# A change to a kernel

A Trainium2 kernel in raw Bass. Each change is traced through the code before it is run; then its result is given, and at the end why.

## The inputs

From the reference program:

~~~python
kernel_name = 'mk_seq_preln_d1_jaxref_r4_13ca23'
~~~

The reference program's inputs, by name, type and shape:

~~~text
L0_attn_x: float32 [8, 512, 256]
L0_attn_wq: float32 [256, 256]
L0_attn_wk: float32 [256, 256]
L0_attn_wv: float32 [256, 256]
L0_attn_wo: float32 [256, 256]
L0_attn_wg1: float32 [256, 128]
L0_attn_wg2: float32 [128, 256]
L0_attn_norm_w: float32 [256]
L0_ffn_centroids: float32 [8, 256]
L0_ffn_ln_g: float32 [8, 256]
L0_ffn_ln_b: float32 [8, 256]
L0_ffn_w1: float32 [8, 1024, 256]
L0_ffn_b1: float32 [8, 1024]
L0_ffn_w2: float32 [8, 256, 1024]
L0_ffn_b2: float32 [8, 256]
~~~

## The kernel

This version passes the check below. Parts that the changes do not touch are left out, as marked.

~~~python
from contextlib import ExitStack
from collections import namedtuple
import numpy as np
import concourse.bass as bass
from concourse import mybir
ALU = mybir.AluOpType
ACT = mybir.ActivationFunctionType
F32 = mybir.dt.float32
BF16 = mybir.dt.bfloat16
F32R = mybir.dt.float32r
I32 = mybir.dt.int32
U8 = mybir.dt.uint8
AX_X = mybir.AxisListType.X
P = 128
EPS = 1e-5
Step = namedtuple("Step", "half par of")
def before(s, n):
    v = s.par - n
    return Step(s.half + v // s.of, v % s.of, s.of)
def number(s):
    return s.half * s.of + s.par
def need(eng, sem, per, s, k):
    base = per * s.par + k + 1
    if not isinstance(s.half, int):
        eng.wait_ge(sem, s.half * (s.of * per) + base)
    elif s.of * per * s.half + base > 1:
        eng.wait_ge(sem, s.of * per * s.half + base)
# ... lines 28 to 30 left out
def build_program(nc, x, wq, wk, wv, wo, wg1, wg2, norm_w, centroids_t, ln_g, ln_b, w1_t, b1, w2_t, b2, out):
    NSEQ, T, D = x.shape
# ... lines 33 to 35 left out
    TJ = T // P
    DC = D // P
    H = D // P
# ... lines 39 to 44 left out
    LEVELS = 7
# ... lines 46 to 55 left out
    with ctx:
        def sb(name, shape, dt):
            return ctx.enter_context(nc.sbuf_tensor(name, shape, dt))
        def sem(name):
            return ctx.enter_context(nc.semaphore(name))
# ... lines 61 to 65 left out
        arena = sb("arena", [P, ARENA], F32)
# ... lines 67 to 81 left out
        xn_high = lay.take_rounded("xn_high", DC * T)
        xn_low = lay.take_rounded("xn_low", DC * T)
        qk = lay.take(H * T)
        wk_high = lay.take_rounded("wk_high", DC * D)
        wk_low = lay.take_rounded("wk_low", DC * D)
        wk_sb = arena[:, lay.at - DC * D:lay.at]
        wq_high = lay.take_rounded("wq_high", DC * D)
        wq_low = lay.take_rounded("wq_low", DC * D)
        wq_sb = arena[:, lay.at - DC * D:lay.at]
        lay = Layout(W2_ALL, PHASE1_AB)
        wvg_high = lay.take_rounded("wvg_high", DC * 2 * D)
        wvg_low = lay.take_rounded("wvg_low", DC * 2 * D)
        wv_sb = arena[:, lay.at - DC * 2 * D:lay.at].rearrange("p (c n) -> p c n", c=DC)[:, :, 0:D]
        wg1_sb = lay.take(DC * G1)
        wg2_sb = lay.take(D)
        wg1_t = lay.take(DC * P)
        q_raw = lay.take(H * T)
        kq = [lay.take(2 * H * T) for _ in range(2)]
# ... lines 100 to 106 left out
        o_sb = lay.take(TJ * D)
        o_t = lay.take(DC * T)
        x_res = lay.take(TJ * D)
        x1 = lay.take(TJ * D)
# ... lines 111 to 178 left out
        bank_a = [ctx.enter_context(nc.psum_tensor(f"bank_a{i}", [P, 512], F32)) for i in range(2)]
        bank_l = [ctx.enter_context(nc.psum_tensor(f"bank_l{i}", [P, 512], F32)) for i in range(2)]
        bank_b = [ctx.enter_context(nc.psum_tensor(f"bank_b{i}", [P, 512], F32)) for i in range(2)]
        bank_c = [ctx.enter_context(nc.psum_tensor(f"bank_c{i}", [P, 512], F32)) for i in range(2)]
        s_x = [sem(f"x_loaded{i}") for i in range(2)]
        s_xres = sem("xres_loaded")
        s_row_out = sem("rows_stored")
        s_wk = sem("wk_loaded")
        s_wq = sem("wq_loaded")
        s_wvg = sem("wvg_loaded")
# ... lines 189 to 196 stand in the diff
        s_w2 = sem("w2_loaded")
        s_b2 = sem("b2_loaded")
        s_const = sem("constants_ready")
        s_setup = sem("setup_step")
        s_held = sem("wait_held")
        s_wo = sem("wo_scaled")
# ... lines 203 to 213 left out
        s_xnt = sem("xnt_high_ready")
        s_xlo = sem("xnt_low_ready")
        s_kz = sem("kz_done")
        s_k = sem("k_ready")
        s_f = sem("f_ready")
        s_f0 = sem("decay0_ready")
        s_qz = sem("qz_done")
        s_qs = sem("q_sigmoid_ready")
        s_q = sem("q_ready")
        s_vg = sem("v_gate_done")
        s_v = sem("v_ready")
        s_gate = sem("gate_ready")
        s_qk = sem("qk_ready")
        s_tree = sem("decay_tree")
        s_q0 = sem("q0_ready")
        s_dz = sem("diag_summed")
# ... lines 230 to 237 left out
        s_state = sem("state_ready")
        s_o = sem("o_done")
        s_og = sem("o_gated")
        s_on = sem("on_ready")
# ... lines 242 to 244 left out
        s_x1 = sem("x1_ready")
# ... lines 246 to 249 left out
        s_aff = sem("aff_ready")
        s_alpha = sem("alpha_ready")
        s_base = sem("base_ready")
        s_zn = sem("zn_ready")
# ... lines 254 to 274 left out
        def tree(buf, l):
            n = H * T
            at = 0 if l == 0 else 2 * n - (2 * n >> l)
            return buf[:, at:at + (n >> l)]
# ... lines 279 to 285 left out
        def keys(buf, h=None):
            n = PAIRS if h is None else PAIRS // H
            return strided(buf, 0 if h is None else h * n * PAIR, [PAIR, n], [K_ODD - K_EVEN, 2], [1, P])
        def queries(buf):
            return strided(buf, Q_EVEN, [PAIR, PAIRS], [1, 2 * P])
# ... lines 291 to 309 left out
        def vg_half(ap, n):
            return ap.rearrange("p (c n) -> p c n", c=DC)[:, :, n * D:(n + 1) * D]
        def split_chunks(ap):
            return ap.rearrange("p (m two s) -> p m two s", two=2, s=P)
# ... lines 314 to 355 left out
        def _(sp):
            sp.sem_inc(s_row_out, 16)
            sp.dma_start(tiles(x_sb[0]), x_t[0]).then_inc(s_x[0], 16)
            sp.dma_start(wk_sb.rearrange("p (c n) -> p c n", c=DC), wk.rearrange("(c p) n -> p c n", p=P)).then_inc(s_wk, 16)
            sp.dma_start(wq_sb.rearrange("p (c n) -> p c n", c=DC), wq.rearrange("(c p) n -> p c n", p=P)).then_inc(s_wq, 16)
# ... lines 361 to 372 left out
            def step(a, b, c, nxt):
# ... lines 374 to 376 left out
                if nxt is not None and b is not None:
                    need_apart(sp, s_xn, TJ, b, TJ)
                    sp.dma_start(tiles(x_sb[nxt.par]), seq_rows(x_t, nxt)).then_inc(s_x[nxt.par], 16)
# ... lines 380 to 399 left out
        def _(pool):
# ... lines 401 to 416 left out
            def make_masks():
                pool.memset(mask_f, 1.0).then_inc(s_setup, 1)
                for side in range(2):
                    pool.wait_ge(s_setup, made + 1 + side * 2 * LEVELS)
# ... lines 421 to 430 left out
                pool.wait_ge(s_setup, made + 1 + 4 * LEVELS)
                pool.sem_inc(s_mask, 1)
            def norm(n, s):
                need_apart(pool, s_mom[n], TJ, s, TJ)
                pool.tensor_scalar(neg_mean[n][:, :], mom[n][:, :, 0], -1.0, None, ALU.mult).then_inc(s_neg[n], 1)
                pool.tensor_scalar(var_eps[n][:, :], mom[n][:, :, 1], EPS, None, ALU.add).then_inc(s_ve[n], 1)
                need(pool, s_ve[n], 1, s, 1)
                pool.tensor_tensor(rstd[n][:, :], var_eps[n][:, :], minus_half[:, 0:TJ], ALU.pow).then_inc(s_rstd[n], 1)
                need(pool, s_rstd[n], 1, s, 1)
                need(pool, s_neg[n], 1, s, 1)
                pool.tensor_tensor(shift[n][:, :], neg_mean[n][:, :], rstd[n][:, :], ALU.mult).then_inc(s_shift[n], 1)
            def double_norm(s):
                need_apart(pool, s_mom["u"], TJ, s, TJ)
                pool.tensor_scalar(neg_mean["u"][:, :], mom["u"][:, :, 0], -1.0, None, ALU.mult).then_inc(s_neg["u"], 1)
                pool.tensor_scalar(var_eps["u"][:, 0:TJ], mom["u"][:, :, 1], EPS, None, ALU.add).then_inc(s_ve["u"], 1)
                pool.tensor_scalar(var_eps["u"][:, TJ:2 * TJ], mom["u"][:, :, 1], 1.0 + EPS, EPS * EPS, ALU.mult,
                                   ALU.add).then_inc(s_ve["u"], 1)
                need(pool, s_ve["u"], 2, s, 2)
                pool.tensor_tensor(rstd["u"][:, :], var_eps["u"][:, :], minus_half[:, :], ALU.pow).then_inc(s_rstd["u"], 1)
                need(pool, s_rstd["u"], 1, s, 1)
                need(pool, s_neg["u"], 1, s, 1)
                pool.tensor_tensor(shift["u"][:, :].rearrange("p (two j) -> p two j", two=2),
                                   neg_mean["u"][:, :].unsqueeze(1).broadcast_to([P, 2, TJ]),
                                   rstd["u"][:, :].rearrange("p (two j) -> p two j", two=2), ALU.mult).then_inc(s_shift["u"], 1)
                pool.tensor_scalar(base_scale[:, :], rstd["u"][:, 0:TJ], 1.0, None, ALU.add).then_inc(s_bscale, 1)
            def step(a, b, c, nxt):
# ... lines 457 to 490 stand in the diff
            pool.wait_ge(s_aff, NSEQ + 1)
            made += 1 + 4 * LEVELS
            own(pool.iota(iota_r, pattern=[[1, P]], base=0, channel_multiplier=0, allow_small_or_imprecise_dtypes=True))
            own(pool.memset(not_below, 0.0))
            own(pool.affine_select(out=not_below, in_=not_below, compare_op=ALU.is_gt, fill=-1.0, base=0,
                                   pattern=[[1, P]], channel_multiplier=-1))
            pool.sem_inc(s_const, 1)
            pool.wait_ge(s_hot, 1)
            pool.tensor_tensor(hot[:, :, 2, :], hot[:, :, 0, :], iota_t[:, 0:NT].unsqueeze(2).broadcast_to(wide),
                               ALU.mult).then_inc(s_hot_t, 1)
            pool.wait_ge(s_row_out, 16 * NSEQ + 16)
            pool.wait_ge(s_idx, 3)
            def gather(t):
                p = t.par
                need(pool, s_yo, 1, before(t, SLOTS), 1)
# ... lines 506 to 509 left out
            def scatter(t):
                p = t.par
                if not isinstance(t.half, int) or t.half > 0:
                    pool.wait_ge(s_out[p], t.half * 16)
# ... lines 514 to 520 left out
            def turn(t):
                if exists(before(t, -SLOTS)):
                    gather(before(t, -SLOTS))
# ... lines 524 to 528 left out
        def _(act):
            start_at_one(act, [s_mix, s_xn, s_f, s_on, s_xnt, s_k, s_qs, s_v, s_gate, s_kt, s_ont, s_x1t, s_alpha, s_zn, s_base, s_xl, s_hr])
            act.dma_start(wg1_sb.rearrange("p (c n) -> p c n", c=DC), wg1.rearrange("(c p) n -> p c n", p=P)).then_inc(s_wvg, 16)
            act.dma_start(wv_sb, wv.rearrange("(c p) n -> p c n", p=P)).then_inc(s_wvg, 16)
            act.dma_start(wg2_sb, wg2).then_inc(s_wvg, 16)
            def copy(dst, src):
                return act.activation(dst, src, ACT.Copy)
            def mix(b, l, h):
                need(act, s_lev, H * LEVELS, b, H * (l - 1) + h + 1 if l > 0 else 0)
                if l == 0:
                    need(act, s_k, H, b, h + 1)
                for odd in range(2):
                    if l > 0:
                        need(act, s_up, 2 * H * LEVELS, b, 2 * (H * (l - 1) + h) + odd + 1)
                    copy(mixed_to(k_mix[l % 2], h, l, odd), mixed_from(kq[b.par], h, l, odd)).then_inc(s_mix, 1)
            def normed(n, dst, src, s, j, done):
                act.activation(dst, tiles(src)[:, j], ACT.Identity, bias=shift[n][:, j:j + 1],
                               scale=rstd[n][:, j:j + 1]).then_inc(done, 1)
            def x_norm(a):
                need(act, s_shift["x"], 1, a, 1)
                need(act, s_tp, DC, a, 0)
                for j in range(TJ):
                    normed("x", tiles(xn)[:, j], x_sb[a.par], a, j, s_xn)
# ... lines 552 to 558 stand in the diff
                if h == 0:
                    need(act, s_k7, 1, before(a, 2), 1)
                act.activation(keys(kq[a.par], h), split_chunks(bank_a[h][:, :]), ACT.Sigmoid).then_inc(s_k, 1)
            def one_minus_k(a, h):
                if h == 0:
                    need(act, s_up, 2 * H * LEVELS, before(a, 2), 2 * H * LEVELS)
                need(act, s_k, H, a, h + 1)
                act.activation(split_chunks(tree(decay[a.par], 0)[:, h * T:(h + 1) * T]), keys(kq[a.par], h), ACT.Copy,
                               bias=1.0, scale=-1.0).then_inc(s_f, 1)
            def q_sigmoid(a, h):
                need(act, s_qz, H, a, h + 1)
                if h == 0:
                    need(act, s_qk, 1, a, 0)
                    need(act, s_q0, 1, a, 0)
                act.activation(q_raw[:, h * T:(h + 1) * T], bank_a[h][:, :], ACT.Sigmoid).then_inc(s_qs, 1)
            def o_norm(c, j):
                need(act, s_shift["o"], 1, c, 1)
                normed("o", tiles(o_sb)[:, j], o_sb, c, j, s_on)
            def o_copy(c, i):
# ... lines 578 to 580 left out
                copy(o_t[:, i * T:(i + 1) * T], bank_c[i][:, :]).then_inc(s_ont, 1)
            def k_tok_copies(b):
                need(act, s_k7, 1, b, 1)
                need(act, s_kv, 2, b, 0)
                copy(k_tok[:, 0:512], bank_b[0][:, :]).then_inc(s_kt, 1)
                copy(k_tok[:, 512:768], bank_b[1][:, 0:256]).then_inc(s_kt, 1)
            def x1_copies(c):
                need(act, s_affz, 1, c, 0)
                for i in range(DC):
                    need(act, s_t2, DC, c, i + 1)
                    copy(x1_t[:, i * T:(i + 1) * T], bank_c[i][:, :]).then_inc(s_x1t, 1)
            def v_copy(a, j):
                if j == 0:
                    need(act, s_o, 2, before(a, 2), 2)
                need(act, s_vg, TJ, a, j + 1)
                copy(tiles(v_sb[a.par])[:, j], bank_a[j % 2][:, 0:D]).then_inc(s_v, 1)
            def gate_sigmoid(a, j):
                if j == 0:
                    need(act, s_og, 2, before(a, 2), 2)
                need(act, s_vg, TJ, a, j + 1)
                act.activation(tiles(gate[a.par])[:, j], bank_a[j % 2][:, D:2 * D], ACT.Sigmoid).then_inc(s_gate, 1)
# ... lines 602 to 604 left out
            def rows_of(c):
# ... lines 606 to 608 left out
                for j in range(TJ):
                    act.activation(tiles(row_sb, RW)[:, j, 0:D], tiles(x1)[:, j], ACT.Identity,
                                   bias=shift["u"][:, TJ + j:TJ + j + 1],
                                   scale=rstd["u"][:, TJ + j:TJ + j + 1]).then_inc(s_zn, 1)
                    act.activation(tiles(row_sb, RW)[:, j, D:2 * D], tiles(x1)[:, j], ACT.Identity,
                                   bias=shift["u"][:, j:j + 1], scale=base_scale[:, j:j + 1]).then_inc(s_base, 1)
            def step(a, b, c, nxt):
                def of(s, f, *args):
                    if s is not None:
                        f(s, *args)
# ... lines 619 to 628 stand in the diff
                of(b, mix, 3, 0)
                if b is not None:
# ... lines 631 to 663 stand in the diff
                    for j in range(TJ):
# ... lines 665 to 675 stand in the diff
            def gains(t):
                e = act.value_load(expert_of(t), min_val=0, max_val=E - 1)
                need(act, s_zt, 1, t, 1)
                need(act, s_h, 2, before(t, 2), 2)
                for i in range(DC):
                    act.activation(xl_t[t.par % 2][:, i * P:(i + 1) * P], bank_b[0][:, i * P:(i + 1) * P], ACT.Identity,
                                   bias=b_col[:, bass.ds(e * DC + i, 1)], scale=g_col[:, bass.ds(e * DC + i, 1)]).then_inc(s_xl, 1)
            def relu(t):
                need(act, s_ye, 1, t, 0)
                for i in range(2):
                    need(act, s_hb, 2, t, i + 1)
                    w = slice(i * F // 2, (i + 1) * F // 2)
                    act.activation(h_act[:, w], h_sb[:, w], ACT.Relu).then_inc(s_hr, 1)
            def turn(t):
                relu(t)
                if exists(before(t, -2)):
                    gains(before(t, -2))
# ... lines 693 to 697 left out
        def _(pe):
            start_at_one(pe, [s_tp, s_kz, s_qz, s_vg, s_dz, s_lev, s_k7, s_kv, s_o, s_ot, s_y, s_t2, s_affz, s_zt, s_h, s_ye])
            def level(b, l, h):
                buf = kq[b.par]
                if l == 0:
                    need(pe, s_q0, 1, b, 1)
                need(pe, s_mix, 2 * H * LEVELS, b, 2 * (H * l + h + 1))
                need(pe, s_pick, 2 * LEVELS, b, 2 * max(l - 1, 0))
                for m in range(h * PAIRS // H, (h + 1) * PAIRS // H):
                    bank = bank_l[l % 2][:, m * P:(m + 1) * P].rearrange("p (two n h) -> p two n h", two=2, h=2 ** l)
                    ins = pe.matmul(bank, k_mix[l % 2][:, m * P:(m + 1) * P], level_queries(buf, m, l), start=True, stop=True)
                ins.then_inc(s_lev, 1)
            def transposes(a, i):
                need(pe, s_xn, TJ, a, TJ)
                need(pe, s_at0, H, a, 0)
                for j in range(TJ):
                    m = pe.transpose(bank_a[i][:, j * P:(j + 1) * P], tiles(xn)[:, j, i * P:(i + 1) * P], ident[:, :])
                m.then_inc(s_tp, 1)
            def channels(high, low, h, bank, i):
                x = slice(i * T, (i + 1) * T)
                w = slice(i * D + h * P, i * D + (h + 1) * P)
                pe.matmul(bank[:, :], high[:, w], xn_high[:, x], start=(i == 0), stop=False)
# ... lines 720 to 727 stand in the diff
            def q_proj(a, h, i):
                need(pe, s_k, H, a, h + 1)
                m = channels(wq_high, wq_low, h, bank_a[h], i)
                if i == DC - 1:
                    m.then_inc(s_qz, 1)
            def gate_weights():
                pe.wait_ge(s_wvg, 48)
                for i in range(DC):
                    m = pe.transpose(bank_b[1][:, i * P:(i + 1) * P], wg1_sb[:, i * P:(i + 1) * P], ident[:, :])
                m.then_inc(s_w1t, 1)
                pe.wait_ge(s_w1tc, 1)
# ... lines 739 to 761 stand in the diff
                need(pe, s_og, 2, b, 0)
                for c in range(TJ - 1):
                    for h in range(H):
                        n = c * H + h
                        m = pe.transpose(bank_b[n // 4][:, n % 4 * P:(n % 4 + 1) * P],
                                         chunk(kq[b.par], h, c, KEY), ident[:, :])
                m.then_inc(s_k7, 1)
            def key_values(b):
                need(pe, s_v, TJ, b, TJ)
                for c in range(TJ - 1):
                    for h in range(H):
# ... lines 773 to 777 left out
                        m = pe.matmul(bank_b[n // 4][:, n % 4 * P:(n % 4 + 1) * P], k_tok[:, n * P:(n + 1) * P],
                                      v_sb[b.par][:, n * P:(n + 1) * P], start=True, stop=True)
                m.then_inc(s_kv, 1)
            def outputs(b, half, between=None):
                need(pe, s_pick, 2 * LEVELS, b, 2 * LEVELS)
                need(pe, s_state, 5, b, 5)
                for c in (2 * half, 2 * half + 1):
                    for h in range(H):
                        dst = bank_b[half][:, c % 2 * D + h * P:c % 2 * D + (h + 1) * P]
                        t0 = h * T + c * P
                        if c > 0:
                            n = (c - 1) * H + h
                            pe.matmul(dst, chunk(kq[b.par], h, c, QUERY), state[:, n * P:(n + 1) * P], start=True, stop=False)
                        m = pe.matmul(dst, attn_t[b.par][:, t0:t0 + P], v_sb[b.par][:, c * D + h * P:c * D + (h + 1) * P],
                                      start=(c == 0), stop=True)
                        if (c % 2, h) == (1, H - 1):
                            m.then_inc(s_o, 1)
# ... lines 795 to 797 left out
            def o_transposes(c, i):
# ... lines 799 to 806 left out
            def out_proj(c, half, j):
                need(pe, s_ont, DC, c, DC)
                for i in range(DC):
                    t0 = i * T + (2 * half + j) * P
                    m = pe.matmul(bank_c[half][:, j * D:(j + 1) * D], o_t[:, t0:t0 + P], wo_sb[:, i * D:(i + 1) * D],
# ... lines 812 to 814 left out
            def x1_transposes(c):
                need(pe, s_x1, 2, c, 2)
                for i in range(DC):
                    for j in range(TJ):
                        m = pe.transpose(bank_c[i][:, j * P:(j + 1) * P], tiles(x1)[:, j, i * P:(i + 1) * P], ident[:, :])
                    m.then_inc(s_t2, 1)
            def affinity(c, n):
# ... lines 822 to 824 left out
                m = pe.matmul(bank_c[0][:, j * E:(j + 1) * E], x1_t[:, i * T + j * P:i * T + (j + 1) * P],
# ... lines 826 to 828 left out
            def step(a, b, c, nxt):
                def of(s, f, *args):
                    if s is not None:
                        f(s, *args)
                if b is not None and isinstance(b.half, int) and number(b) == 0:
                    pe.wait_ge(s_wo, DC)
                    pe.wait_ge(s_small, 64)
                    for i in range(DC):
                        m = pe.matmul(bank_c[0][:, 0:E], ones[:, :], cent_sb[:, i * E:(i + 1) * E], start=(i == 0), stop=(i == DC - 1))
                    m.then_inc(s_csum, 1)
                if c is not None and isinstance(c.half, int) and number(c) == 0:
                    pe.wait_ge(s_cent, 1)
                of(b, level, 0, 0)
# ... lines 842 to 882 stand in the diff
                    of(c, x1_transposes)
                    for n in range(DC * TJ):
# ... lines 885 to 899 stand in the diff
            pe.matmul(bank_a[0][:, 0:WIDE], not_below, onehot, start=True, stop=True)
            pe.matmul(bank_a[1][:, 0:WIDE], ones[:, :], onehot, start=True, stop=True).then_inc(s_rank, 1)
            for g in range(4):
                pe.wait_ge(s_hot, g + 3)
                pe.wait_ge(s_hot_t, 1)
                for t in range(g * NT // 4, (g + 1) * NT // 4):
                    m = pe.matmul(bank_b[1][:, 0:3 * TS], lo_hot[:, t * P:(t + 1) * P], hi_hot[:, t * 3 * TS:(t + 1) * 3 * TS],
                                  start=(t == 0), stop=(t == NT - 1))
            m.then_inc(s_inv, 1)
            def z_transposes(t):
                p = t.par
                pe.wait_ge(s_rows[p], t.half * 16 + 16)
                need(pe, s_xl, DC, t, 0)
                for i in range(DC):
                    m = pe.transpose(bank_b[0][:, i * P:(i + 1) * P], gathered[p][:, i * P:(i + 1) * P], ident[:, :])
                m.then_inc(s_zt, 1)
            def up(t):
                need(pe, s_xl, DC, t, DC)
                pe.wait_ge(s_w1[t.par], t.half * 16 + 16)
                for k in range(FC):
                    if k % 4 == 0:
                        need(pe, s_hb, 2, before(t, 1), k // 4 + 1)
                    for i in range(DC):
                        m = pe.matmul(bank_a[k // 4][:, k % 4 * P:(k % 4 + 1) * P], w1_now[t.par][:, i * F + k * P:i * F + (k + 1) * P],
                                      xl_t[t.par % 2][:, i * P:(i + 1) * P], start=(i == 0), stop=(i == DC - 1))
                    if k % 4 == 3:
                        m.then_inc(s_h, 1)
            def down(t):
                p = t.par % 2
                e = pe.value_load(expert_of(t), min_val=0, max_val=E - 1)
                need(pe, s_yb, 1, before(t, 2), 1)
# ... lines 931 to 949 left out
        def _(dve):
            start_at_one(dve, [*s_stat.values(), *s_mom.values(), s_xlo, s_f0, s_q, s_up, s_pick, s_state, s_og,
                               s_x1, s_at0, s_aff, s_best, s_hb, s_yb, s_yo])
            def sums(n, src, js):
                for j in js:
                    dve.bn_stats(stat[n][:, j, :], tiles(src)[:, j]).then_inc(s_stat[n], 1)
# ... lines 956 to 963 left out
            def x_stats(a):
                dve.wait_ge(s_x[a.par], a.half * 16 + 16)
                need(dve, s_mom["x"], TJ, a, 0)
                stats("x", x_sb[a.par], a)
            def xn_low_part(a, i):
                need(dve, s_xnt, DC, a, i + 1)
                x = slice(i * T, (i + 1) * T)
                dve.tensor_tensor(xn_low[:, x], bank_a[i][:, :], xn_high[:, x], ALU.subtract).then_inc(s_xlo, 1)
            def update(b, l, h):
# ... lines 973 to 976 left out
                for second in range(2):
                    half = updated(kq[b.par], h, l, second)
                    dve.tensor_tensor(half, half, factor(decay[b.par], h, l, second), ALU.mult).then_inc(s_up, 1)
            def pick(b, l):
# ... lines 981 to 984 left out
                for odd in range(2):
# ... lines 986 to 988 left out
                    dve.copy_predicated(picked(attn_t[b.par], l, odd), mask, scores.rearrange("p m (n h) -> p m n h", h=2 ** l)).then_inc(s_pick, 1)
            def attn_diagonal(a, h):
                need(dve, s_o, 2, before(a, 2), 2)
                need(dve, s_dz, H, a, h + 1)
                dve.tensor_tensor(attn_t[a.par][:, h * T:(h + 1) * T].rearrange("p (n t) -> p n t", t=P),
                                  bank_a[h][:, :].rearrange("p (n t) -> p n t", t=P),
                                  ident[:, :].unsqueeze(1).broadcast_to([P, TJ, P]), ALU.mult).then_inc(s_at0, 1)
            def affinities(c):
                need(dve, s_rstd["u"], 1, c, 1)
                need(dve, s_affz, 1, c, 1)
                dve.tensor_tensor(aff_of(c).rearrange("p (j e) -> p j e", e=E),
                                  bank_c[0][:, 0:TJ * E].rearrange("p (j e) -> p j e", e=E),
                                  rstd["u"][:, 0:TJ].unsqueeze(2).broadcast_to([P, TJ, E]), ALU.mult).then_inc(s_aff, 1)
                need(dve, s_aff, 1, c, 1)
# ... lines 1003 to 1005 left out
            def centre():
                dve.wait_ge(s_csum, 1)
                cent = cent_sb[:, :].rearrange("p (c e) -> p c e", e=E)
                dve.scalar_tensor_tensor(out=cent, in0=bank_c[0][:, 0:E].unsqueeze(1).broadcast_to([P, DC, E]), scalar=-1.0 / D,
                                         in1=cent, op0=ALU.mult, op1=ALU.add).then_inc(s_cent, 1)
            def decays(a, h):
                need(dve, s_f, H, a, h + 1)
                f = tree(decay[a.par], 0)[:, h * T:(h + 1) * T]
                dve.scalar_tensor_tensor(out=f, in0=f, scalar=0.5, in1=f, op0=ALU.is_equal,
                                         op1=ALU.subtract).then_inc(s_f0, 1)
            def q_mult(a, h):
                need(dve, s_qs, H, a, h + 1)
                dve.tensor_tensor(q_raw[:, h * T:(h + 1) * T], bank_a[h][:, :], q_raw[:, h * T:(h + 1) * T],
                                  ALU.mult).then_inc(s_q, 1)
            def residual(c, half):
                need(dve, s_y, 2, c, half + 1)
                if half == 0:
                    dve.wait_ge(s_xres, number(c) * 16 + 16)
                    need(dve, s_zn, TJ, c, 0)
                    need(dve, s_base, TJ, c, 0)
                    need(dve, s_t2, DC, c, 0)
# ... lines 1027 to 1032 stand in the diff
                for c in range(1, TJ - 1):
                    for h in range(H):
                        n = c * H + h
                        if h == 0:
                            need(dve, s_state, 5, b, 2 * c - 1)
                        if n == 4:
                            need(dve, s_kv, 2, b, 2)
                        dve.scalar_tensor_tensor(out=state[:, n * P:(n + 1) * P], in0=state[:, (n - H) * P:(n - H + 1) * P],
                                                 scalar=f7[:, h * TJ + c:h * TJ + c + 1],
                                                 in1=bank_b[n // 4][:, n % 4 * P:(n % 4 + 1) * P],
                                                 op0=ALU.mult, op1=ALU.add).then_inc(s_state, 1)
            def gating(b, i):
                if i == 0:
                    need(dve, s_gate, TJ, b, TJ)
                    need(dve, s_ot, DC, b, 0)
                need(dve, s_o, 2, b, i + 1)
                w = slice(i * 512, i * 512 + 512)
                dve.scalar_tensor_tensor(out=o_sb[:, w], in0=bank_b[i][:, :], scalar=QSCALE, in1=gate[b.par][:, w],
                                         op0=ALU.mult, op1=ALU.mult).then_inc(s_og, 1)
            def step(a, b, c, nxt):
# ... lines 1053 to 1067 stand in the diff
                        of(a, xn_low_part, 0)
                    if l > 0:
                        of(b, pick, l - 1)
# ... lines 1071 to 1133 stand in the diff
                                  ALU.mult).then_inc(s_wo, 1)
            pipeline(dve, step)
            done = 0
            def own(ins):
                nonlocal done
                done += 1
                ins.then_inc(s_r, 1)
# ... lines 1141 to 1147 left out
            dve.wait_ge(s_aff, NSEQ + 1)
            dve.wait_ge(s_zn, TJ * NSEQ + 1)
            dve.wait_ge(s_base, TJ * NSEQ + 1)
            own(dve.tensor_reduce(aff_max, te(aff[:, :]), AX_X, ALU.max))
            own(dve.tensor_tensor(te(is_max), te(aff[:, :]), over_e(aff_max), ALU.is_equal))
            own(dve.scalar_tensor_tensor(out=te(is_max), in0=te(is_max), scalar=-float(E), in1=over_t(iota_e[:, :]),
                                         op0=ALU.mult, op1=ALU.add))
# ... lines 1155 to 1159 left out
            own(dve.tensor_copy(count_e.rearrange("p (e t) -> p t e", e=E), te(bank_a[1][:, 0:WIDE])))
            own(dve.tensor_tensor_scan(out=cum_e, data0=ones_wide(), data1=count_e, initial=0.0, op0=ALU.mult, op1=ALU.add))
# ... lines 1162 to 1187 left out
            dve.tensor_scalar(hot[:, :, 1, :], hot[:, :, 0, :], iota_p[:, 0:1], None, ALU.mult).then_inc(s_hot, 1)
# ... lines 1189 to 1216 left out
            def finish(t):
# ... lines 1218 to 1223 left out
                if not isinstance(t.half, int) or t.half > 0:
                    dve.wait_ge(s_out[p], t.half * 16)
                dve.scalar_tensor_tensor(out=y_out[p], in0=y_sb, scalar=gathered[p][:, 2 * D:2 * D + 1],
                                         in1=gathered[p][:, D:2 * D], op0=ALU.mult, op1=ALU.add).then_inc(s_yo, 1)
# ... lines 1228 to 1239 left out
def kernel(**inputs):
# ... lines 1241 to 1249 left out
    E, F, D = g["ffn_w1"].shape
# ... lines 1251 to 1268 left out
~~~

## The check

Each version is built for the chip and then run in the instruction-level simulator with its race detector on. The run must end, and the outputs must be finite and agree with the reference within bounds. A version can fail by a data race, a semaphore race, a deadlock, NaN or inf, wrong values, a read of memory that it has not written, or a refusal by the build. The simulator fills memory that was never written with NaN and refuses most reads of bytes that still belong to an earlier tile. The race detector takes semaphore waits and drains, with what follows from them, as order. Queue order serves between TensorE's matmuls and transposes, except in the row-tile case below; on another engine it does not order a compute instruction's write after an earlier compute instruction's read, whatever the distance. It also counts as data races, when nothing orders them, two engines on one PSUM bank and 32-partition quadrant, reads included; two matmuls from different row tiles of one tiling mode into one bank and quadrant; and two Pool instructions in which different Q7 cores both read or both write the same 16 partitions, the cores being counted from each operand's start partition. A wait on an engine's compute instruction covers its earlier compute instructions. Most reads of SBUF or PSUM bytes last written under another tensor's name are refused, padding included.

## Change 1, to the kernel above

~~~diff
--- before.py
+++ after.py
@@ -189,8 +189,10 @@
         s_w1t = sem("wg1_transposed")
         s_w1tc = sem("wg1_transpose_copied")
         s_w12 = sem("gate_weights_multiplied")
-        s_whigh = sem("weights_high_ready")
-        s_wlow = sem("weights_low_ready")
+        s_vghigh = sem("v_gate_weights_high_ready")
+        s_vglow = sem("v_gate_weights_low_ready")
+        s_whigh = sem("kq_weights_high_ready")
+        s_wlow = sem("kq_weights_low_ready")
         s_wo_in = sem("wo_loaded")
         s_small = sem("small_loaded")
         s_w1 = [sem(f"w1_loaded{i}") for i in range(SLOTS)]
@@ -457,34 +459,33 @@
                 if c is not None and b is not None:
                     need(pool, s_on, TJ, c, 0)
                     norm("o", c)
+                if c is not None:
+                    need(pool, s_zn, TJ, c, 0)
+                    need(pool, s_base, TJ, c, 0)
+                    need(pool, s_aff, 1, c, 0)
+                    double_norm(c)
                 if nxt is not None:
                     need(pool, s_xn, TJ, nxt, 0)
                     norm("x", nxt)
+                if a is None and b is not None:
+                    need(pool, s_on, TJ, b, 0)
+                    norm("o", b)
                 if a is not None:
                     dec = decay[a.par]
                     need(pool, s_f0, H, a, H)
+                    need(pool, s_q, H, a, H)
+                    need(pool, s_o, 2, before(a, 2), 2)
+                    pool.tensor_tensor(queries(kq[a.par]), q_raw.rearrange("p (m s) -> p m s", s=2 * P),
+                                       tree(dec, 0).rearrange("p (m s) -> p m s", s=2 * P), ALU.mult).then_inc(s_q0, 1)
+                    need(pool, s_k, H, a, H)
+                    need(pool, s_dz, H, a, 0)
+                    pool.tensor_tensor(split_chunks(qk), split_chunks(q_raw), keys(kq[a.par]), ALU.mult).then_inc(s_qk, 1)
                     need(pool, s_state, 5, before(a, 2), 5)
                     for l in range(1, LEVELS + 1):
                         if l > 1:
                             need(pool, s_tree, LEVELS, a, l - 1)
                         two = tree(dec, l - 1).rearrange("p (n two) -> p n two", two=2)
                         pool.tensor_tensor(tree(dec, l), two[:, :, 0], two[:, :, 1], ALU.mult).then_inc(s_tree, 1)
-                    need(pool, s_q, H, a, H)
-                    need(pool, s_k, H, a, H)
-                    need(pool, s_dz, H, a, 0)
-                    pool.tensor_tensor(split_chunks(qk), split_chunks(q_raw), keys(kq[a.par]), ALU.mult).then_inc(s_qk, 1)
-                if c is not None:
-                    need(pool, s_zn, TJ, c, 0)
-                    need(pool, s_base, TJ, c, 0)
-                    need(pool, s_aff, 1, c, 0)
-                    double_norm(c)
-                if a is None and b is not None:
-                    need(pool, s_on, TJ, b, 0)
-                    norm("o", b)
-                if a is not None:
-                    need(pool, s_o, 2, before(a, 2), 2)
-                    pool.tensor_tensor(queries(kq[a.par]), q_raw.rearrange("p (m s) -> p m s", s=2 * P),
-                                       tree(dec, 0).rearrange("p (m s) -> p m s", s=2 * P), ALU.mult).then_inc(s_q0, 1)
             norm("x", Step(0, 0, 2))
             make_masks()
             pipeline(pool, step)
@@ -552,7 +553,7 @@
             def xn_copy(a, i):
                 need(act, s_tp, DC, a, i + 1)
                 if i == 0:
-                    need(act, s_vg, TJ, a, 0)
+                    need(act, s_qz, H, a, 0)
                 copy(xn_high[:, i * T:(i + 1) * T], bank_a[i][:, :]).then_inc(s_xnt, 1)
             def k_sigmoid(a, h):
                 need(act, s_kz, H, a, h + 1)
@@ -619,10 +620,12 @@
                 of(a, xn_copy, 0)
                 of(b, mix, 1, 0)
                 of(a, xn_copy, 1)
-                of(b, mix, 1, 1)
-                of(a, k_sigmoid, 0)
-                of(b, mix, 2, 0)
-                of(b, mix, 2, 1)
+                for l, h in ((1, 1), (2, 0), (2, 1)):
+                    of(b, mix, l, h)
+                def evict(j):
+                    of(a, v_copy, j)
+                    of(a, gate_sigmoid, j)
+                evict(0)
                 if b is not None:
                     of(c, o_norm, 0)
                     of(c, o_norm, 1)
@@ -631,33 +634,30 @@
                     of(c, o_norm, 2)
                     of(c, o_norm, 3)
                 of(b, mix, 3, 1)
-                of(a, k_sigmoid, 1)
-                of(a, one_minus_k, 0)
+                evict(1)
                 of(b, mix, 4, 0)
-                of(a, q_sigmoid, 0)
                 of(c, o_copy, 0)
                 of(b, mix, 4, 1)
+                evict(2)
+                of(b, mix, 5, 0)
                 of(c, o_copy, 1)
-                of(a, one_minus_k, 1)
-                for l in (5, 6):
-                    for h in range(H):
-                        of(b, mix, l, h)
+                of(b, mix, 5, 1)
+                evict(3)
+                of(b, mix, 6, 0)
+                of(b, mix, 6, 1)
+                if b is None and a is not None:
+                    act.wait_ge(s_wk, 16)
+                    copy(wk_high, wk_sb).then_inc(s_whigh, 1)
+                    act.wait_ge(s_wq, 16)
+                    copy(wq_high, wq_sb).then_inc(s_whigh, 1)
+                for h in range(H):
+                    of(a, k_sigmoid, h)
+                    of(a, one_minus_k, h)
+                of(b, k_tok_copies)
+                for h in range(H):
+                    of(a, q_sigmoid, h)
+                of(c, x1_copies)
                 of(nxt, x_norm)
-                of(a, q_sigmoid, 1)
-                of(b, k_tok_copies)
-                if b is None and a is not None:
-                    act.wait_ge(s_wvg, 48)
-                    copy(vg_half(wvg_high, 0), wv_sb).then_inc(s_whigh, 1)
-                    act.wait_ge(s_w1t, 1)
-                    copy(wg1_t, bank_b[1][:, 0:DC * P]).then_inc(s_w1tc, 1)
-                    act.wait_ge(s_w12, 1)
-                    copy(vg_half(wvg_high, 1), bank_b[0][:, :].rearrange("p (c n) -> p c n", c=DC)).then_inc(s_whigh, 1)
-                for j in range(TJ - 1):
-                    of(a, v_copy, j)
-                    of(a, gate_sigmoid, j)
-                of(c, x1_copies)
-                of(a, v_copy, TJ - 1)
-                of(a, gate_sigmoid, TJ - 1)
                 of(a, mix, 0, 0)
                 of(a, mix, 0, 1)
                 if a is None and b is not None:
@@ -665,11 +665,13 @@
                         o_norm(b, j)
                 of(c, rows_of)
                 of(c, alphas)
+            act.wait_ge(s_wvg, 48)
+            copy(vg_half(wvg_high, 0), wv_sb).then_inc(s_vghigh, 1)
             x_norm(Step(0, 0, 2))
-            act.wait_ge(s_wk, 16)
-            copy(wk_high, wk_sb).then_inc(s_whigh, 1)
-            act.wait_ge(s_wq, 16)
-            copy(wq_high, wq_sb).then_inc(s_whigh, 1)
+            act.wait_ge(s_w1t, 1)
+            copy(wg1_t, bank_b[1][:, 0:DC * P]).then_inc(s_w1tc, 1)
+            act.wait_ge(s_w12, 1)
+            copy(vg_half(wvg_high, 1), bank_b[0][:, :].rearrange("p (c n) -> p c n", c=DC)).then_inc(s_vghigh, 1)
             pipeline(act, step)
             act.wait_ge(s_small, 64)
             act.wait_ge(s_idx, 3)
@@ -720,8 +722,8 @@
                 pe.matmul(bank[:, :], low[:, w], xn_high[:, x], start=False, stop=False)
                 return pe.matmul(bank[:, :], high[:, w], xn_low[:, x], start=False, stop=(i == DC - 1))
             def k_proj(a, h, i):
-                need(pe, s_xnt, DC, a, max(h, i) + 1)
-                need(pe, s_xlo, DC, a, max(h, i) + 1)
+                need(pe, s_v, TJ, a, h + 3)
+                need(pe, s_gate, TJ, a, h + 3)
                 m = channels(wk_high, wk_low, h, bank_a[h], i)
                 if i == DC - 1:
                     m.then_inc(s_kz, 1)
@@ -739,23 +741,22 @@
                 for i in range(DC):
                     m = pe.matmul(bank_b[0][:, i * D:(i + 1) * D], wg1_t[:, i * P:(i + 1) * P], wg2_sb, start=True, stop=True)
                 m.then_inc(s_w12, 1)
-            def v_gate(a, j):
+            def v_gate(a, j, i):
                 if j < 2:
-                    need(pe, s_q, H, a, j + 1)
+                    need(pe, s_xnt, DC, a, DC)
+                    need(pe, s_xlo, DC, a, DC)
                 else:
                     need(pe, s_v, TJ, a, j - 1)
                     need(pe, s_gate, TJ, a, j - 1)
-                for i in range(DC):
-                    x = slice(i * T + j * P, i * T + (j + 1) * P)
-                    w = slice(i * 2 * D, (i + 1) * 2 * D)
-                    pe.matmul(bank_a[j % 2][:, :], xn_high[:, x], wvg_high[:, w], start=(i == 0), stop=False)
-                    pe.matmul(bank_a[j % 2][:, :], xn_high[:, x], wvg_low[:, w], start=False, stop=False)
-                    m = pe.matmul(bank_a[j % 2][:, :], xn_low[:, x], wvg_high[:, w], start=False, stop=(i == DC - 1))
-                m.then_inc(s_vg, 1)
+                x = slice(i * T + j * P, i * T + (j + 1) * P)
+                w = slice(i * 2 * D, (i + 1) * 2 * D)
+                pe.matmul(bank_a[j % 2][:, :], xn_high[:, x], wvg_high[:, w], start=(i == 0), stop=False)
+                pe.matmul(bank_a[j % 2][:, :], xn_high[:, x], wvg_low[:, w], start=False, stop=False)
+                m = pe.matmul(bank_a[j % 2][:, :], xn_low[:, x], wvg_high[:, w], start=False, stop=(i == DC - 1))
+                if i == DC - 1:
+                    m.then_inc(s_vg, 1)
             def diagonal(a, h):
                 need(pe, s_qk, 1, a, 1)
-                need(pe, s_v, TJ, a, h + 3)
-                need(pe, s_gate, TJ, a, h + 3)
                 pe.matmul(bank_a[h][:, :], ones[:, :], qk[:, h * T:(h + 1) * T], start=True, stop=True).then_inc(s_dz, 1)
             def k_transposes(b):
                 need(pe, s_up, 2 * H * LEVELS, b, 2 * H * LEVELS)
@@ -842,41 +843,37 @@
                 of(a, transposes, 0)
                 of(a, transposes, 1)
                 of(b, level, 0, 1)
-                of(a, k_proj, 0, 0)
-                of(b, level, 1, 0)
-                of(a, k_proj, 0, 1)
-                of(b, level, 1, 1)
-                of(a, k_proj, 1, 0)
-                of(b, level, 2, 0)
-                of(a, k_proj, 1, 1)
-                of(b, level, 2, 1)
-                of(a, q_proj, 0, 0)
+                if b is None and a is not None:
+                    pe.wait_ge(s_vghigh, 2)
+                    pe.wait_ge(s_vglow, 2)
+                for l, h, i in ((1, 0, 0), (1, 1, 0), (2, 0, 1), (2, 1, 1)):
+                    of(b, level, l, h)
+                    of(a, v_gate, i, h)
                 of(b, level, 3, 0)
-                of(a, q_proj, 0, 1)
+                of(a, v_gate, 2, 0)
+                of(c, o_transposes, 0)
                 of(b, level, 3, 1)
-                of(c, o_transposes, 0)
+                of(a, v_gate, 2, 1)
                 of(c, o_transposes, 1)
                 of(b, level, 4, 0)
-                of(a, q_proj, 1, 0)
+                of(a, v_gate, 3, 0)
                 of(b, level, 4, 1)
-                of(c, out_proj, 0, 0)
-                of(b, level, 5, 0)
-                of(c, out_proj, 0, 1)
-                of(b, level, 5, 1)
-                of(c, out_proj, 1, 0)
-                of(b, level, 6, 0)
-                of(c, out_proj, 1, 1)
-                of(b, level, 6, 1)
-                of(a, q_proj, 1, 1)
+                of(a, v_gate, 3, 1)
+                for l, h, half, j in ((5, 0, 0, 0), (5, 1, 0, 1), (6, 0, 1, 0), (6, 1, 1, 1)):
+                    of(b, level, l, h)
+                    of(c, out_proj, half, j)
                 if b is None and a is not None:
-                    gate_weights()
-                    pe.wait_ge(s_whigh, 4)
-                    pe.wait_ge(s_wlow, 4)
-                of(a, v_gate, 0)
+                    pe.wait_ge(s_whigh, 2)
+                    pe.wait_ge(s_wlow, 2)
+                for h in range(H):
+                    for i in range(DC):
+                        of(a, k_proj, h, i)
                 of(b, k_transposes)
-                of(a, v_gate, 1)
+                for i in range(DC):
+                    of(a, q_proj, 0, i)
                 of(b, key_values)
-                of(a, v_gate, 2)
+                for i in range(DC):
+                    of(a, q_proj, 1, i)
                 if a is None:
                     of(b, outputs, 0)
                     of(b, outputs, 1)
@@ -885,15 +882,13 @@
                         of(c, affinity, n)
                     return
                 of(c, x1_transposes)
-                of(a, v_gate, 3)
-                of(a, diagonal, 0)
                 if b is not None:
                     outputs(b, 0, None if c is None else lambda n: affinity(c, n))
+                of(b, outputs, 1)
+                of(a, diagonal, 0)
                 of(a, diagonal, 1)
-                of(b, outputs, 1)
             pe.wait_ge(s_const, 1)
-            pe.wait_ge(s_whigh, 2)
-            pe.wait_ge(s_wlow, 2)
+            gate_weights()
             pipeline(pe, step)
             pe.wait_ge(s_r, 5)
             pe.wait_ge(s_const, 2)
@@ -1027,6 +1022,7 @@
                 w = slice(half * 512, half * 512 + 512)
                 dve.tensor_tensor(x1[:, w], bank_c[half][:, :], x_res[:, w], ALU.add).then_inc(s_x1, 1)
             def states(b):
+                need(dve, s_tree, LEVELS, b, LEVELS)
                 need(dve, s_kv, 2, b, 1)
                 f7 = tree(decay[b.par], LEVELS)
                 dve.tensor_copy(state[:, 0:D], bank_b[0][:, 0:D]).then_inc(s_state, 1)
@@ -1053,15 +1049,6 @@
                 def of(s, f, *args):
                     if s is not None:
                         f(s, *args)
-                def output(b, affinities_of=None, diagonal_of=None):
-                    of(diagonal_of, attn_diagonal, 0)
-                    of(b, gating, 0)
-                    if b is not None:
-                        need(dve, s_og, 2, b, 1)
-                        sums("o", o_sb, (0, 1))
-                    of(affinities_of, affinities)
-                    of(diagonal_of, attn_diagonal, 1)
-                    of(b, gating, 1)
                 def level(l):
                     of(b, update, l, 0)
                     if l == 0:
@@ -1071,63 +1058,63 @@
                     of(b, update, l, 1)
                     if l == 0:
                         of(a, xn_low_part, 1)
+                def first_half(b):
+                    gating(b, 0)
+                    need(dve, s_og, 2, b, 1)
+                    sums("o", o_sb, (0, 1))
                 level(0)
                 if c is not None and b is not None:
                     need(dve, s_og, 2, c, 2)
                     sums("o", o_sb, (2, 3))
                     moments("o", c)
-                level(1)
-                level(2)
-                of(nxt, x_stats)
-                level(3)
-                of(a, decays, 0)
-                level(4)
-                of(a, q_mult, 0)
-                level(5)
-                of(a, decays, 1)
-                level(6)
+                for l in range(1, LEVELS):
+                    level(l)
                 if b is None and a is not None:
-                    dve.wait_ge(s_whigh, 3)
-                    dve.tensor_tensor(vg_half(wvg_low, 0), wv_sb, vg_half(wvg_high, 0), ALU.subtract).then_inc(s_wlow, 1)
-                    dve.wait_ge(s_whigh, 4)
-                    dve.tensor_tensor(vg_half(wvg_low, 1), bank_b[0][:, :].rearrange("p (c n) -> p c n", c=DC),
-                                      vg_half(wvg_high, 1), ALU.subtract).then_inc(s_wlow, 1)
+                    dve.wait_ge(s_whigh, 1)
+                    dve.tensor_tensor(wk_low, wk_sb, wk_high, ALU.subtract).then_inc(s_wlow, 1)
+                    dve.wait_ge(s_whigh, 2)
+                    dve.tensor_tensor(wq_low, wq_sb, wq_high, ALU.subtract).then_inc(s_wlow, 1)
                 of(b, pick, 6)
                 if c is not None:
                     for half in range(2):
                         residual(c, half)
-                        if a is None:
-                            need(dve, s_x1, 2, c, half + 1)
-                            sums("u", x1, (2 * half, 2 * half + 1))
-                of(a, q_mult, 1)
-                if c is not None:
-                    if a is not None:
-                        need(dve, s_x1, 2, c, 2)
-                        sums("u", x1, range(TJ))
+                        need(dve, s_x1, 2, c, half + 1)
+                        sums("u", x1, (2 * half, 2 * half + 1))
                     moments("u", c)
                 if a is None:
                     of(b, states)
-                    of(b, output)
+                    of(b, first_half)
+                    of(b, gating, 1)
                     if b is not None:
                         need(dve, s_og, 2, b, 2)
                         sums("o", o_sb, (2, 3))
                         moments("o", b)
                     of(c, affinities)
                     return
+                of(nxt, x_stats)
+                of(a, decays, 0)
+                of(a, decays, 1)
+                of(a, q_mult, 0)
                 of(b, states)
+                of(a, q_mult, 1)
                 if b is not None and c is None:
                     centre()
-                output(b, c, a)
+                of(b, first_half)
+                of(c, affinities)
+                of(b, gating, 1)
+                of(a, attn_diagonal, 0)
+                of(a, attn_diagonal, 1)
                 if b is None:
                     dve.wait_ge(s_mask, 1)
                     dve.tensor_copy(masks[:, :].rearrange("p (l m s) -> p l m s", m=PAIRS, s=HALF),
                                     mask_f.rearrange("p (l s) -> p l s", s=HALF).unsqueeze(2).broadcast_to([P, 2 * LEVELS, PAIRS, HALF])).then_inc(s_mask, 1)
                     dve.wait_ge(s_mask, 2)
             x_stats(Step(0, 0, 2))
-            dve.wait_ge(s_whigh, 1)
-            dve.tensor_tensor(wk_low, wk_sb, wk_high, ALU.subtract).then_inc(s_wlow, 1)
-            dve.wait_ge(s_whigh, 2)
-            dve.tensor_tensor(wq_low, wq_sb, wq_high, ALU.subtract).then_inc(s_wlow, 1)
+            dve.wait_ge(s_vghigh, 1)
+            dve.tensor_tensor(vg_half(wvg_low, 0), wv_sb, vg_half(wvg_high, 0), ALU.subtract).then_inc(s_vglow, 1)
+            dve.wait_ge(s_vghigh, 2)
+            dve.tensor_tensor(vg_half(wvg_low, 1), bank_b[0][:, :].rearrange("p (c n) -> p c n", c=DC),
+                              vg_half(wvg_high, 1), ALU.subtract).then_inc(s_vglow, 1)
             dve.wait_ge(s_wo_in, 32)
             for i in range(DC):
                 dve.tensor_scalar(wo_sb[:, i * D:(i + 1) * D], wo_sb[:, i * D:(i + 1) * D], norm_col[:, i:i + 1], None,
~~~

### Trace

1. The hunks in order.
- Semaphores: `s_vghigh`/`s_vglow` split off from `s_whigh`/`s_wlow`.
- Pool step: `double_norm(c)` moves ahead of `norm("x", nxt)`; the order becomes q0, qk, tree (it was tree, qk, q0).
- ACT: `xn_copy` waits on `s_qz` instead of `s_vg`; evictions of V and gate come first, k and q sigmoids later; wk/wq rounding moves into the first step, wvg rounding into the prologue.
- PE: `k_proj` waits on `s_v`/`s_gate`; `v_gate(a, j, i)` is split by chunk; `diagonal` loses its `s_v`/`s_gate` waits; the step is reordered; `gate_weights` moves to the prologue.
- DVE: `states` gains `s_tree`; `output` is replaced by `first_half`; the step is reordered; the weight low parts swap places.

2. Prologue: can it block? DVE begins with `x_stats(0)`, so Pool's first norm can run. ACT waits `s_wvg` 48, raises `s_vghigh` to 1, runs `x_norm`, waits `s_w1t`. PE's `gate_weights` transposes into bank_b[1], raises `s_w1t`, waits `s_w1tc`, writes bank_b[0], raises `s_w12`. ACT reads bank_b[0] and raises `s_vghigh` to 2; DVE reads bank_b[0] only after `dve.wait_ge(s_vghigh, 2)`. The two readers never share the bank in time. PE next writes bank_b in `k_transposes`, after `pe.wait_ge(s_vglow, 2)`. Each semaphore of this weight chain has one incrementing engine. No block and no conflict.

3. First step, a=0. The order (j,i) is (0,0),(0,1),(1,0),(1,1), then 2 and 3 with both chunks. Each j starts with `start=(i == 0)` in its own bank_a[j%2] and increments `s_vg` at i=1: four increments. The low and high weights are ready by the waits on 2. Then ACT waits `s_wk`, `s_wq` and raises `s_whigh` to 2; DVE's `s_wlow` follows, and PE waits both before `k_proj`. ACT reaches this after `evict(3)`, whose `s_vg` 4 does not depend on it. Closed.

4. Ownership of bank_a, one step. `transposes` wait on `s_at0`. xn_copy and xn_low read; v_gate j=0,1 waits `s_xnt` DC and `s_xlo` DC. v_gate 2 waits `s_v` and `s_gate` 1, v_gate 3 waits 2. `k_proj(h)` asks for h+3: 3 for bank 0 (j=2 gone), 4 for bank 1 (j=3 gone). `q_proj(h)` waits `s_k` h+1. Does `diagonal` still wait for the q readers after losing two lines? It waits `s_qk`, raised by Pool after `need(pool, s_q, H, a, H)`, and q_mult follows the sigmoid. Every reader is covered.

5. xn_high/xn_low reuse: the last reader is now `q_proj` h=1, whose last matmul brings `s_qz` to H. `need(act, s_qz, H, a, 0)` covers all earlier PE reads; xn_low's writer waits on `s_xnt`, which follows it. `s_qz` is in PE's `start_at_one`, so the first trip passes.

6. Does a middle step hang? PE level(3,0) needs mix(3,0), which ACT issues after evict(0); evict(0) needs `s_vg` 1, issued by PE before level(2,0). evict(1) needs v_gate(1,1), before level(3,0). v_gate(2,0) needs evict(0). evict(2) needs v_gate(2,1), before level(4,0); mix(5,0) sits behind it, and level(5,0) comes later. out_proj needs both o_copies; o_copy 1 follows mix(5,0), whose inputs are earlier. evict(3) needs v_gate(3,1), ahead of level(5,0). No cycle here.

7. Second half of the step. PE: k_proj, k_transposes, q_proj 0, key_values, q_proj 1, x1_transposes, outputs, diagonal. ACT: k sigmoids, k_tok_copies, q_sigmoid 0 and 1, x1_copies, x_norm. k_tok_copies precede q_sigmoid 1, so key_values can run ahead of q_proj 1. DVE residuals precede PE's x1_transposes. DVE q_mult 0 is ahead of states, q_mult 1 behind it; states needs `s_kv`, which precedes q_proj 1. Pool's double_norm needs moments "u", which DVE produces before x_stats; norm "x" follows and x_norm is released. q0 needs q_mult 1 and nothing waiting on q0. Gating and affinities follow outputs, and diagonal comes last on both engines. No cycle.

8. Last steps, a None: states, first_half, gating, moments "o" precede affinities on DVE; Pool runs double_norm(c), then norm("o", b), as the producers do. ACT's x1_copies waits for x1_transposes; PE runs outputs first, whose k_tok copies ACT has already issued. Free of a hang.

9. Earlier writes to SBUF. v_copy and gate_sigmoid now come early, but wait on `s_o` and `s_og` of a-2, finished in the preceding step. The first sums("u") overwrite the stat after residual's `s_zn` wait, which follows the previous shift and so the previous moments. q_raw: q_sigmoid waits both `s_qk` and `s_q0`.

10. The decay tree now comes after qk. Previously `s_dz` (through `s_qk`) covered the tree for DVE; now it covers only q0 and qk. Who reads the tree? `states` reads level 7, and the added `need(dve, s_tree, LEVELS, b, LEVELS)` orders it. `update` reads `factor(decay[b.par], h, l, second)`, for l up to 6. Its waits (lines 973 to 976) are left out. The added wait for exactly level 7 fits an update that already waits per level, but the printed lines do not settle it. This remains the one open place.

11. Write side of the tree: Pool waits `s_state` 5 of a-2, and states now waits `s_tree` 7, so old Pool reads are also finished. ACT's one_minus_k of a+2 overwrites level 0; o_norm earlier in that step depends on norm "o", which follows states of a. Closed. In-place `update` against qk's read of keys: attn_diagonal's `s_dz` wait still orders that, and q0 is older than qk on Pool.

12. Forecast: no hang, bank conflict or stale read follows from the printed lines. The riskiest new access is the tree read after `s_qk`; for level 7 the added `s_tree` wait closes it, for levels 1 to 6 it rests on unprinted waits. If those are absent, the first failure would be a data race. A pass is expected.

Verdict before the run: it passes the check (chance of passing: 77 in 100).

### Result

The version passed the check. It also gave the right result on a Trainium2 chip.

## Why change 1 passed

A near version failed with a data race:

~~~text
RaceCondition: Single-core race (core 0)
READ(arena) without proper synchronization with prior op WRITE(arena) which is Pool instruction #58, but this READ is only synchronized with Pool instructions through #57.
Prior Instruction I-548 :  PL TensorTensor wait:S[decay_tree]>=7 out=[dt.float32@arena_set+26352:[[45328, 128], [1, 8]]] in=[dt.float32@arena_set+26336:[[45328, 128], [2, 8]], dt.float32@arena_set+26337:[[45328, 128], [2, 8]]] op=AluOpType.mult  update:S[decay_tree]++1
[cut]
~~~

From that version to this one:

~~~diff
--- before.py
+++ after.py
@@ -1023,4 +1023,5 @@
                 dve.tensor_tensor(x1[:, w], bank_c[half][:, :], x_res[:, w], ALU.add).then_inc(s_x1, 1)
             def states(b):
+                need(dve, s_tree, LEVELS, b, LEVELS)
                 need(dve, s_kv, 2, b, 1)
                 f7 = tree(decay[b.par], LEVELS)
~~~

The easiest place to break was the decay tree. Before the change, Pool built the tree and then did `qk`, so DVE's `need(dve, s_dz, H, a, h + 1)` in `attn_diagonal` also covered the tree: `diagonal` waits for `s_qk`, and a wait on an engine's compute instruction covers its earlier compute instructions, as the check's text states. Now q0 and `qk` come first and the tree last, so that chain stops short of it.

`states` reads level 7 through `f7 = tree(decay[b.par], LEVELS)`. What protects that read is the added `need(dve, s_tree, LEVELS, b, LEVELS)`.

The near version lacks only that line. Its message names Pool's I-548, a multiply that writes 8 elements and waits for `decay_tree` at 7. With H*T = 1024, level 7 has 1024 >> 7 = 8 elements, and its input begins 16 elements earlier, as level 6 does (2016 against 2032). The reader is not named; it is likely a `scalar_tensor_tensor` of `states` taking `f7` as its scalar. It was ordered through Pool #57, one short of #58.

The other moves hold: the bank_a users hand over through `s_v`/`s_gate`, `s_k` and `s_qk`, and the xn buffers through `s_qz`. The rule comes from the check's text and the message.

The trace in hindsight. Step 10 decided it: it saw that `s_dz` no longer covers the tree and that the new `s_tree` wait orders the level 7 read. Step 12 named the same line.

The counts agree: four `s_vg` increments, `k_proj` asking for 3 and then 4, and `s_tree` 7 before `f7`.

Step 10 left levels 1 to 6 open because the waits of `update` are left out. The passing run settles that doubt for the simulator. The near message supports it: that read was ordered through #57, likely the level 6 write, and only level 7 was missing. The hang questions of steps 6 to 8 are settled for the run made, and the right result on the chip is stated separately.

To carry over. When a producer's instructions are reordered on one engine, check every reader that relied on a later instruction's semaphore to cover an earlier write, and find a wait that now covers the last write, here tree level 7.
